# A change to a kernel

A Trainium2 kernel in raw Bass. Each change is traced through the code before it is run; then its result is given, and at the end why.

## The inputs

From the reference program:

~~~python
kernel_name = 'mk_recurrent_d1_jaxref_r8_78caa7'
~~~

The reference program's inputs, by name, type and shape:

~~~text
L0_attn_hidden_states: float32 [2, 1024, 512]
L0_attn_in_proj_w: float32 [10304, 512]
L0_attn_conv_weight: float32 [6144, 4]
L0_attn_conv_bias: float32 [6144]
L0_attn_dt_bias: float32 [64]
L0_attn_A_log: float32 [64]
L0_attn_D: float32 [64]
L0_attn_norm_weight: float32 [4096]
L0_attn_out_proj_w: float32 [512, 4096]
L0_ffn_lora_A: float32 [8, 16, 512]
L0_ffn_lora_B: float32 [8, 512, 16]
L0_ffn_W: float32 [512, 512]
L0_ffn_bias: float32 [512]
L0_ffn_lora_weights: float32 [8]
~~~

## The kernel

This version passes the check below. Parts that the changes do not touch are left out, as marked.

~~~python
from contextlib import ExitStack
import concourse.bass as bass
from concourse import mybir
F32 = mybir.dt.float32
F32R = mybir.dt.float32r
ALU = mybir.AluOpType
ACT = mybir.ActivationFunctionType
P = 128
BATCH, SEQ, DM = 2, 1024, 512
HEADS, HD, NS, GROUPS, TAPS = 64, 64, 128, 8, 4
INNER = HEADS * HD
GC = INNER // GROUPS
GH = HEADS // GROUPS
CONV = INNER + 2 * GROUPS * NS
KT = DM // P
XT = GC // P
MT = XT + 2
BLK = 512
NCH = SEQ // P
CPB = BLK // P
# ... lines 21 to 26 left out
NB = GROUPS * NBLK * BATCH
N = NB * CPB
TOK = BATCH * NCH
DRAIN = 2
CONV_AT, GATE_AT = 14, 20
STEPS = GATE_AT + CPB + 2
# ... lines 33 to 39 stand in the diff
        self.engine, self.passed = engine, {}
    def wait_ge(self, sem, n):
        if n > self.passed.get(sem.name, 0):
            self.passed[sem.name] = n
            self.engine.wait_ge(sem, n)
def batch(i):
    return i // (NCH * GROUPS)
def group(i):
    return i // NCH
def inner(i):
    return (NCH - 1) * (i // NCH) + min(i % NCH, NCH - 2) + 1
# ... lines 51 to 60 left out
def conv_no(nb, m):
    return nb * MT + tile_order(nb).index(m)
def conv_early(i):
    nb, r = i // CPB + 1, i % CPB
    return nb * MT + 2 * r - 1 if r and nb < NB else None
def conv_late(i):
    nb, r = i // CPB + 1, i % CPB
    return nb * MT + 2 * r if r < CPB - 1 and nb < NB else None
def taps_done(k):
    return (TAPS - 1) * (k + 1)
def tile_of(k):
    nb, at = divmod(k, MT)
# ... lines 73 to 86 left out
def heads_bc(ap, n=HD):
    return ap.unsqueeze(2).to_broadcast([P, GH, n])
def by_head(ap):
    return ap.rearrange("p (h c) -> p h c", h=GH)
def build(nc, hidden, w_in_t, conv_w, conv_b, dt_bias, a_log, d_skip, norm_w, w_out_t,
          lora_a, lora_b_t, w_ffn_t, ffn_bias, lora_w, out):
    ctx = ExitStack()
    with ctx:
        def sb(name, shape, dt=F32):
            return ctx.enter_context(nc.sbuf_tensor(name, shape, dt))
# ... lines 97 to 105 left out
        dskip_sb = sb("dskip_sb", [P, INNER // P])
# ... lines 107 to 113 left out
        wgate_hi = sb("wgate_hi", [P, KT, GC], F32R)
        wgate_lo = sb("wgate_lo", [P, KT, GC], F32R)
        wout_hi = sb("wout_hi", [P, XT, DM], F32R)
        wout_lo = sb("wout_lo", [P, XT, DM], F32R)
        stage = [sb(f"stage{i}", [P, KT * GC]) for i in range(2)]
# ... lines 119 to 127 stand in the diff
        cpre = [sb(f"cpre{i}", [P, GH, P]) for i in range(2)]
        ynt_hi = sb("ynt_hi", [P, XT, P], F32R)
        ynt_lo = sb("ynt_lo", [P, XT, P], F32R)
        state = [sb(f"state{i}", [NS, GC]) for i in range(2)]
# ... lines 132 to 135 left out
        eye8 = sb("eye8", [P, GH, P])
# ... lines 137 to 139 left out
        last = [sb(f"last{i}", [P, GH, 1]) for i in range(3)]
# ... lines 141 to 155 left out
        turned_x, ps_g = bank("turned_x"), bank("ps_g")
        ps_gate, ps_out, ps_y, ps_s = bank("ps_gate"), bank("ps_out"), bank("ps_y"), bank("ps_s")
        turned = [turned_x, ps_g]
        S = {name: sem(name) for name in """
            lora_par par eye loraw lora_b stat mv var half rstd norm turn_x hi lo
            wffn landed_ffn landed_dt mm_ffn ffn_wl ffn_wh ffn_lo biased ffn_copy ffn_act landed_bias ffn_st0 ffn_st1 ffn_st2 ffn_st3
            nega mm_dt z absz e u negc lnu ru cru dt da dexp zero estart dstart pfx mm_pt pt
            st_decays10 st_decays11 st_decays00 st_decays01 st_totals10 st_totals11 st_totals00 st_totals01
            st_prefix0 st_prefix1 landed_totals0 landed_totals1
            landed_stage0 landed_stage1 scaled hi_dt lo_dt hi_cx lo_cx hi_cbc lo_cbc hi_gate lo_gate
            hi_out lo_out
# ... lines 167 to 173 stand in the diff
        landed_x = [sem(f"landed_x{c}") for c in range(NCH)]
        landed_prefix = [sem(f"landed_prefix{c}") for c in range(NCH)]
        landed_stage = [S["landed_stage0"], S["landed_stage1"]]
        landed_decay = [S["landed_decay0"], S["landed_decay1"], S["landed_decay2"]]
# ... lines 178 to 182 left out
        landed_totals = [S["landed_totals0"], S["landed_totals1"]]
# ... lines 184 to 189 left out
        scratch = xc[1][:, :, :].rearrange("p m c -> p (m c)")
        lora_a_sb, lora_b_sb, lora_bs_sb, bias_sb = (scratch[:, i * DM:(i + 1) * DM] for i in range(4))
        room = xc[0][:, :, :].rearrange("p m c -> p (m c)")
        ffn_raw = room[:, 0:KT * DM].rearrange("p (t c) -> p t c", t=KT)
        dt_raw = room[:, KT * DM:KT * (DM + P)].rearrange("p (t c) -> p t c", t=KT)
        def in_cols(a, n):
            return w_in_t[:, a:a + n].rearrange("(t p) c -> p t c", p=P)
        def staged(at, cols):
# ... lines 198 to 204 stand in the diff
            return sgate[:, k % CPB, :, :] if k // CPB % 2 == 0 else sgate[:, :, k % CPB, :]
        def gate_bank(k):
            return ps_y if k < CPB and k % 2 == 0 else ps_gate
        def gate_of(m):
            return sgate[:, :, m % CPB, :] if m // CPB % 2 == 0 else sgate[:, m % CPB, :, :]
        def decay_room(i):
            if i in AHEAD:
                at = AHEAD.index(i)
                return stage[1][:, GH * P:] if at == 0 else stage[0][:, (at - 1) * GH * P:at * GH * P]
            return decay[i % 3][:, :]
        def last_room(i):
            return last[AHEAD.index(i)] if i in AHEAD else last[0]
        def decays_landed(i):
            return (landed_ahead[AHEAD.index(i)], 16) if i in AHEAD else (landed_decay[i % 3], 16 * (i // 3 + 1))
        def lasts(i):
            return (S["last_ahead"], AHEAD.index(i)) if i in AHEAD else (S["last"], inner(i))
        def scanned(i):
            return (S["scan_ahead"], AHEAD.index(i) + 1) if i in AHEAD else (S["scan"], i + 1)
        def y_bank(m):
            return ps_gate if m >= TAIL and (m - TAIL) % 2 == 0 else ps_y
# ... lines 225 to 228 left out
        def turns(ps):
            return ps[:, :].rearrange("p (t c) -> p t c", t=KT)
        def chunk_cols(c):
            return slice(c * P, (c + 1) * P)
        def block_cols(c):
            return chunk_cols(c % CPB)
# ... lines 235 to 249 left out
        def _(e):
# ... lines 251 to 262 left out
            def rate_totals(q):
                b, j = RATES[q]
                first = j * CPB
# ... lines 266 to 269 left out
                w.wait_ge(S["pt"], q + 1)
                e.dma_start(totals_d[b:b + 1, first:first + CPB],
                            prefix_dt[P - 1:P, first:first + CPB, 0:HEADS]).then_inc(st_totals[b, j], 16)
# ... lines 273 to 285 left out
            def fetch_conv_x(g):
                at = 0 if g == 0 else 1
# ... lines 288 to 419 left out
            for i in range(N + DRAIN):
                f = finished(i)
                g, at = divmod(i, NCH)
                left = BATCH * GROUPS - 1 - g
# ... lines 424 to 453 left out
            w.wait_ge(S["stored"], 16 * TOK)
# ... lines 455 to 458 left out
            for st in ffn_st:
                w.wait_ge(st, 16 * TOK // CPB)
# ... lines 461 to 463 left out
        def _(e):
            w = Waits(e)
            def split_hi(hi, raw, tiles, done):
                for t in tiles:
                    e.activation(hi[:, t, :], raw[:, t, :], ACT.Copy).then_inc(done, 1)
            def split_gate(g, tiles):
                w.wait_ge(landed_stage[0], 32 + 32 * g)
                for t in tiles:
                    w.wait_ge(S["mm_gate"], NCH * g - CPB + t + 1 if g > 0 else 0)
                    e.activation(wgate_hi[:, :, chunk_cols(t)], staged(0, GC)[:, :, chunk_cols(t)],
                                 ACT.Copy).then_inc(S["hi_gate"], 1)
# ... lines 475 to 481 left out
            def split_conv_bc(g, tiles):
# ... lines 483 to 485 left out
                split_hi(wconv_hi[:, :, GC:], staged(1, 2 * NS), tiles, S["hi_cbc"])
            def conv(k):
                nb, m, blk, tile = tile_of(k)
                ps, acc = ps_conv[k % 2], xc[nb % 2][:, m, :]
                tap = convw_sb[:, tile, TAPS - 1:TAPS]
                w.wait_ge(S["mm_conv"], k + 1)
                if blk == 0:
                    w.wait_ge(S["edge_sum"], (TAPS - 1) * (nb // NBLK))
                    e.activation(tails[:, m, :], ps[:, BLK - TAPS + 1:], ACT.Copy).then_inc(S["tail"], 1)
                w.wait_ge(S["par"], 128)
                if nb == 0:
                    w.wait_ge(S["ffn_wh"], KT)
                    w.wait_ge(S["ffn_lo"], KT)
                elif nb == 1:
# ... lines 500 to 506 stand in the diff
                    w.wait_ge(S["edge_sum"], (TAPS - 1) * (nb // NBLK + 1))
                    for c in range(first):
                        e.activation(acc[:, c:c + 1], ps[:, c:c + 1], ACT.Identity, bias=edge[:, m, c:c + 1], scale=tap)
                e.activation(acc[:, first:], ps[:, first:], ACT.Identity, bias=convb_sb[:, tile, 0:1],
                             scale=tap).then_inc(S["tap0"], 1)
            def silu(k):
                nb, m, blk, tile = tile_of(k)
                w.wait_ge(S["taps"], taps_done(k))
                e.activation(xc[nb % 2][:, m, :], xc[nb % 2][:, m, :], ACT.Silu).then_inc(S["silu"], 1)
            def rate(q, part):
                b, j = RATES[q]
                zs, es, us, ds = rate_rooms(q)
                if part == 0:
                    w.wait_ge(S["mm_dt"], q + 1)
                    w.wait_ge(S["par"], 128)
                    if q == 2:
                        w.wait_ge(S["pfx"], 1)
                    if q == 3:
                        w.wait_ge(S["turn_x"], TOK)
# ... lines 526 to 531 left out
                elif part == 2:
# ... lines 533 to 539 left out
                    e.activation(us, ds, ACT.Exp, scale=-1.0).then_inc(S["ru"], 1)
# ... lines 541 to 543 left out
                elif part == 5:
# ... lines 545 to 548 left out
                    e.activation(prefix_dt[:, j * CPB:(j + 1) * CPB, :],
                                 ps_s[:, :].rearrange("p (c i) -> p c i", i=P), ACT.Copy).then_inc(S["pt"], 1)
            def norm_hi(t):
# ... lines 552 to 557 left out
                e.activation(xn_hi[:, :, chunk_cols(c)], turns(ps), ACT.Copy).then_inc(S["hi"], 1)
            e.dma_start(loraw_sb[:, :], lora_w).then_inc(S["lora_par"], 16)
            for dst, src in [(dtb_sb[0:HEADS, :], dt_bias), (dtb_sb[HEADS:P, :], dt_bias),
# ... lines 561 to 563 left out
                e.dma_start(dst, src).then_inc(S["par"], 16)
            def gate_silu(k):
                w.wait_ge(S["mm_gate"], k + 1)
                w.wait_ge(S["yg"], k - CPB + 1 if k >= CPB else 0)
                if k < CPB:
                    w.wait_ge(ffn_st[k], 16 * TOK // CPB)
                e.activation(gate_slot(k), turns(gate_bank(k)), ACT.Silu).then_inc(S["sgate"], 1)
            for s in range(STEPS):
                if 1 <= s <= TOK:
                    norm_hi(s - 1)
                if s == 3:
                    w.wait_ge(S["landed_dt"], 32)
                    for t in range(KT):
                        e.activation(dt_hi[:, t, :], dt_raw[:, t, :], ACT.Copy).then_inc(S["hi_dt"], 1)
                    for t in range(KT):
                        w.wait_ge(S["ffn_wl"], t + 1)
                        e.activation(wout_hi[:, t, :], ffn_raw[:, t, :], ACT.Copy).then_inc(S["ffn_wh"], 1)
# ... lines 581 to 586 left out
                if t is not None:
                    w.wait_ge(S["mm_ffn"], KT + t + 1)
                    w.wait_ge(S["biased"], t - 1)
                    e.activation(ffn_room[t % 2][:, :], (ps_y if t % 2 == 0 else ps_gate)[:, :],
                                 ACT.Copy).then_inc(S["ffn_copy"], 1)
# ... lines 592 to 611 left out
            for i in range(N + DRAIN):
                m, u = i - 1, i - DRAIN
                g, at = divmod(i, NCH)
                left = BATCH * GROUPS - 1 - g
# ... lines 616 to 619 left out
                if i < N and at == 1:
                    w.wait_ge(S["scaled"], XT * (g + 1))
                    w.wait_ge(S["mm_ffn"], KT + TOK)
                    w.wait_ge(S["mm_out"], NCH * g)
                    split_hi(wout_hi, staged(0, DM), range(XT), S["hi_out"])
                if SCALED_DTX <= i < N:
                    w.wait_ge(S["mm_t"], i + 1)
                    w.wait_ge(landed_prefix[at], 32)
                    w.wait_ge(S["mm_in"], i - 1)
                    first = at * P + HEADS + g % GROUPS * GH
                    for h in range(GH - 1):
                        e.activation(dtx[i % 2][:, h * HD:(h + 1) * HD], turned_x[:, h * HD:(h + 1) * HD], ACT.Copy,
                                     scale=steps[:, first + h:first + h + 1])
                    e.activation(dtx[i % 2][:, (GH - 1) * HD:], turned_x[:, (GH - 1) * HD:], ACT.Copy,
                                 scale=steps[:, first + GH - 1:first + GH]).then_inc(S["dtx"], 1)
# ... lines 635 to 641 stand in the diff
                    w.wait_ge(S["half"], 2)
                    if i < N and at < NCH - 1:
# ... lines 644 to 649 stand in the diff
                    if m == 0:
                        w.wait_ge(S["mm_pt"], 2)
# ... lines 652 to 666 stand in the diff
                    w.wait_ge(S["yg"], m + 1)
                    w.wait_ge(S["mm_out"], m)
                    w.wait_ge(S["mm_dt"], len(RATES))
                    e.activation(ynt_hi[:, :, :], turns(y_bank(m)), ACT.Copy).then_inc(S["hi2"], 1)
                for k in gated(i):
                    gate_silu(k)
                if i < N:
                    if at == 3 and left:
                        split_gate(g + 1, (0, 1))
                    if at == 5 and left:
                        split_gate(g + 1, (2, 3))
                    if at == 0:
                        w.wait_ge(landed_stage[0], 48 + 32 * g)
                        w.wait_ge(S["par"], 128)
                        for t in range(XT):
                            tile = g % GROUPS * XT + t
                            e.activation(staged(0, DM)[:, t, :], staged(0, DM)[:, t, :], ACT.Copy,
                                         scale=normw_sb[:, tile:tile + 1]).then_inc(S["scaled"], 1)
# ... lines 685 to 696 left out
        def _(e):
            w = Waits(e)
            def stats_of(t):
# ... lines 700 to 706 left out
                e.tensor_scalar(rstd[:, c:c + 1], mean_var[:, c, 1:2], EPS, None, ALU.add).then_inc(S["var"], 1)
            def norm_apply(t):
# ... lines 709 to 711 left out
                e.tensor_scalar(buf, buf, mean_var[:, c, 0:1], rstd[:, c:c + 1], ALU.subtract,
                                ALU.mult).then_inc(S["norm"], 1)
            def norm_lo(t):
                b, c = token(t)
                cols = chunk_cols(c)
# ... lines 717 to 721 left out
                e.tensor_tensor(xn_lo[:, :, cols], turns(ps), xn_hi[:, :, cols].bitcast(F32),
                                ALU.subtract).then_inc(S["lo"], 1)
            def taps(k):
                nb, m, blk, tile = tile_of(k)
                ps, acc = ps_conv[k % 2], xc[nb % 2][:, m, :]
                w.wait_ge(S["tap0"], k + 1)
                for d in range(1, TAPS):
                    w.wait_ge(S["taps"], taps_done(k - 1) + d - 1 if d > 1 else 0)
                    e.scalar_tensor_tensor(acc[:, d:], ps[:, 0:BLK - d], convw_sb[:, tile, TAPS - 1 - d:TAPS - d],
                                           acc[:, d:], ALU.mult, ALU.add).then_inc(S["taps"], 1)
            def rate(q, part):
# ... lines 733 to 747 left out
                elif part == 3:
# ... lines 749 to 752 left out
                    e.tensor_tensor(ds, ds, es, ALU.subtract).then_inc(S["dt"], 1)
                    w.wait_ge(S["dt"], 2 * q + 1)
                    e.scalar_tensor_tensor(ds, zs, 0.0, ds, ALU.max, ALU.add).then_inc(S["dt"], 1)
                    w.wait_ge(S["dt"], 2 * q + 2)
                    w.wait_ge(S["nega"], 3)
                    e.tensor_scalar(us, ds, nega_sb[:, 0:1], EXP_ZERO, ALU.mult, ALU.max).then_inc(S["da"], 1)
                elif part == 4:
# ... lines 760 to 767 left out
                    e.tensor_tensor_scan(ds[heads, :], es[heads, :], zs[heads, :], 0.0, ALU.mult,
                                         ALU.add).then_inc(S["pfx"], 1)
            for s in range(STEPS):
# ... lines 771 to 776 left out
                if s == 1:
                    w.wait_ge(S["lora_par"], 16)
                    e.tensor_scalar(loraw_sb[:, :], loraw_sb[:, :], LORA_SCALE, None, ALU.mult).then_inc(S["loraw"], 1)
                    w.wait_ge(S["wffn"], 32)
                    w.wait_ge(S["loraw"], 1)
                    e.tensor_scalar(lora_bs_sb, lora_b_sb, loraw_sb[:, 0:1], None, ALU.mult).then_inc(S["lora_b"], 1)
                if s == 3:
                    w.wait_ge(S["landed_ffn"], 16)
                    for t in range(KT):
                        w.wait_ge(S["mm_ffn"], t + 1)
                        e.tensor_tensor(ffn_raw[:, t, :], ffn_raw[:, t, :], ps_conv[t % 2][:, :],
                                        ALU.add).then_inc(S["ffn_wl"], 1)
                if s == 4:
                    w.wait_ge(S["par"], 128)
                    e.tensor_scalar(nega_sb[:, :], nega_sb[:, :], A_LOG_MAX, None, ALU.min).then_inc(S["nega"], 1)
                if s == 6:
                    w.wait_ge(S["nega"], 2)
                    e.tensor_scalar(nega_sb[:, :], nega_sb[:, :], -1.0, None, ALU.mult).then_inc(S["nega"], 1)
# ... lines 795 to 802 left out
            def fin(f, sums):
# ... lines 804 to 807 left out
                e.tensor_tensor(acc, acc, factor, ALU.mult).then_inc(S["fin1"], 1)
                w.wait_ge(S["fin1"], f + 1)
                w.wait_ge(S["fin2"], f)
                e.tensor_tensor(acc, acc, addend, ALU.add).then_inc(S["fin2"], 1)
            def fin_in_place(u, f):
                acc = out_sum[:, f % NCH, :]
                w.wait_ge(S["osum"], u - NCH + 1)
                e.scalar_tensor_tensor(ps_out[:, :], ps_out[:, :], rstd_col[:, u % 2:u % 2 + 1], acc, ALU.mult,
                                       ALU.add).then_inc(S["osum"], 1)
            def fin_rest(u, f):
                acc = out_sum[:, f % NCH, :]
                factor, addend, _ = last_rooms(f)
                w.wait_ge(S["osum"], u + 1)
                w.wait_ge(S["ffn_act"], f + 1)
                e.tensor_tensor(ps_out[:, :], ps_out[:, :], factor, ALU.mult).then_inc(S["fin1"], 1)
# ... lines 823 to 828 stand in the diff
            def scan(i):
                d = decay_room(i)
                w.wait_ge(*decays_landed(i))
                w.wait_ge(S["eye"], 2)
                e.tensor_tensor_scan(d, d, eye8[:, :, :].rearrange("p h i -> p (h i)"), 0.0,
# ... lines 834 to 840 stand in the diff
                                    ALU.mult).then_inc(lasts(i)[0], 1)
            def mixing_matrix(i):
                u, d = i - DRAIN, decay_room(i)
                w.wait_ge(*scanned(i))
# ... lines 845 to 851 stand in the diff
                    w.wait_ge(S["last"], inner(TAIL))
                e.tensor_tensor(by_head(d), by_head(d), ps_g[:, P:2 * P].unsqueeze(1).to_broadcast([P, GH, P]),
                                ALU.mult).then_inc(S["M"], 1)
            for i in range(N + DRAIN):
                m, u = i - 1, i - DRAIN
# ... lines 857 to 862 stand in the diff
                    w.wait_ge(S["sdec"], decayed(m - 1) if m > 0 else 0)
                    if cm > 0:
                        e.tensor_tensor(new[:, :], ps_s[:, :], new[:, :], ALU.add).then_inc(S["state"], 1)
# ... lines 866 to 896 stand in the diff
                        w.wait_ge(S["mm_out"], u + 1)
                        w.wait_ge(S["rstd2"], u + 1)
                    if group(u) % GROUPS == 0:
                        if batch(u) > 0:
                            w.wait_ge(S["stored"], 16 * (u % NCH + 1))
                        e.tensor_scalar(acc, ps_out[:, :], scale, None, ALU.mult).then_inc(S["osum"], 1)
                    elif u == N - 1:
                        factor = last_rooms(TOK - 1)[0]
                        fin(TOK - 1, u - NCH + 1)
                        w.wait_ge(S["mm_out"], u + 1)
                        w.wait_ge(S["rstd2"], u + 1)
                        e.scalar_tensor_tensor(factor, ps_out[:, :], scale, factor, ALU.mult,
                                               ALU.mult).then_inc(S["last_out"], 1)
                        w.wait_ge(S["last_out"], 1)
                        w.wait_ge(S["fin2"], TOK)
                        e.tensor_tensor(acc, acc, factor, ALU.add).then_inc(S["osum"], 1)
                    elif finished(i) is not None and in_place(finished(i)):
                        fin_in_place(u, finished(i))
# ... lines 915 to 926 stand in the diff
                    e.tensor_tensor(ynt_lo[:, :, :], turns(y_bank(m)), ynt_hi[:, :, :].bitcast(F32),
                                    ALU.subtract).then_inc(S["lo2"], 1)
                f = finished(i)
                if f is not None and in_place(f):
# ... lines 931 to 933 left out
                if i < N and conv_early(i) is not None:
                    taps(conv_early(i))
                for k in {TAIL - 4: (N - 1,), TAIL - 2: (N - 3,), TAIL + 1: (N - 2,)}.get(i, ()):
                    scan(k)
        @block.gpsimd
        def _(e):
            w = Waits(e)
            def split_lo(lo, raw, hi, tiles, done):
                for t in tiles:
                    e.tensor_tensor(lo[:, t, :], raw[:, t, :], hi[:, t, :].bitcast(F32), ALU.subtract).then_inc(done, 1)
            def split_gate(g, tiles):
                for t in tiles:
                    cols = chunk_cols(t)
                    w.wait_ge(S["hi_gate"], XT * g + t + 1)
                    e.tensor_tensor(wgate_lo[:, :, cols], staged(0, GC)[:, :, cols], wgate_hi[:, :, cols].bitcast(F32),
                                    ALU.subtract).then_inc(S["lo_gate"], 1)
# ... lines 950 to 961 left out
            def edges(g):
# ... lines 963 to 965 left out
                w.wait_ge(S["par"], 128)
                for d in range(TAPS - 1, 0, -1):
                    w.wait_ge(S["edge_sum"], (TAPS - 1) * g + TAPS - 1 - d)
                    e.tensor_tensor(edge_in[:, :, 0:d], tails[:, :, TAPS - 1 - d:],
                                    convw_sb[:, tiles, TAPS - 1 - d:TAPS - d].to_broadcast([P, MT, d]),
                                    ALU.mult).then_inc(S["edge_in"], 1)
                    w.wait_ge(S["edge_in"], (TAPS - 1) * g + TAPS - d)
                    before = convb_sb[:, tiles, :].to_broadcast([P, MT, d]) if d == TAPS - 1 else edge[:, :, 0:d]
                    e.tensor_tensor(edge[:, :, 0:d], edge_in[:, :, 0:d], before,
                                    ALU.add).then_inc(S["edge_sum"], 1)
# ... lines 976 to 980 left out
            def fin_multiply(f):
# ... lines 982 to 984 left out
                w.wait_ge(S["osum"], (b * GROUPS + GROUPS - 1) * NCH + c + 1)
                w.wait_ge(S["ffn_act"], f + 1)
                e.tensor_tensor(acc, acc, factor, ALU.mult).then_inc(S["fin1"], 1)
            def fin_add(f):
# ... lines 989 to 991 left out
                e.tensor_tensor(acc, acc, last_rooms(f)[1], ALU.add).then_inc(S["fin2"], 1)
            e.memset(eye8[:, :, :], 0.0).then_inc(S["eye"], 1)
            w.wait_ge(S["eye"], 1)
            e.affine_select(out=eye8[:, :, :], in_=eye8[:, :, :], compare_op=ALU.not_equal, fill=1.0, base=0,
                            pattern=[[0, GH], [-1, P]], channel_multiplier=1).then_inc(S["eye"], 1)
# ... lines 997 to 999 left out
            for s in range(STEPS):
                if s < TOK:
                    norm_rstd(s)
                if s == 3:
                    for t in range(KT):
                        w.wait_ge(S["hi_dt"], t + 1)
                        e.tensor_tensor(dt_lo[:, t, :], dt_raw[:, t, :], dt_hi[:, t, :].bitcast(F32),
                                        ALU.subtract).then_inc(S["lo_dt"], 1)
# ... lines 1008 to 1013 left out
                if t is not None:
# ... lines 1015 to 1017 left out
                    e.tensor_tensor(ffn_out[t % CPB], ffn_room[t % 2][:, :], bias_sb, ALU.add).then_inc(S["biased"], 1)
# ... lines 1019 to 1024 left out
            def left_of_state(i):
                k = later(i) - 1
                w.wait_ge(landed_rows[k % 2], 16 * (k // 2 + 1))
                w.wait_ge(S["silu"], conv_no(i // CPB, XT + 1) + 1)
                e.tensor_tensor(cpre[k % 2][:, :, :], cpre[k % 2][:, :, :],
                                xc[i // CPB % 2][:, XT + 1, block_cols(i % NCH)].unsqueeze(1).to_broadcast(
                                    [P, GH, P]), ALU.mult).then_inc(S["cpre"], 1)
            for i in range(N + DRAIN):
                m, u = i - 1, i - DRAIN
                f = finished(i)
                if u >= 0:
                    col = slice(u % 2, u % 2 + 1)
                    w.wait_ge(S["var2"], u + 1)
                    w.wait_ge(S["osum"], u - 1)
                    e.tensor_tensor(rstd_col[:, col], mean_square[:, col], half[:, :], ALU.pow).then_inc(S["rstd2"], 1)
                if i < N:
                    g, at = divmod(i, NCH)
                    left = BATCH * GROUPS - 1 - g
                    if at == 1:
                        if g == 0:
                            w.wait_ge(S["last"], inner(i))
# ... lines 1046 to 1056 left out
                if 0 <= m < N:
                    bm, cm, gm = batch(m), m % NCH, group(m) % GROUPS
                    w.wait_ge(S["square"], m + 1)
                    e.tensor_tensor(square[:, 0:2 * P], square[:, 0:2 * P], square[:, 2 * P:], ALU.add).then_inc(S["sum1"], 1)
                    w.wait_ge(S["sum1"], m + 1)
                    w.wait_ge(S["mm_ssq"], m)
                    e.tensor_tensor(square_sum[:, :], square[:, 0:P], square[:, P:2 * P], ALU.add).then_inc(S["sum2"], 1)
                    if cm < NCH - 2:
                        new, dec = state[(group(m) + cm) % 2], state[(group(m) + cm + 1) % 2]
                        w.wait_ge(S["state"], inner(m))
                        if bm == 0:
                            w.wait_ge(S["pt"], 3 + (cm + 1) // CPB)
                            w.wait_ge(landed_totals[(cm + 1) // CPB], 16)
                        else:
                            w.wait_ge(landed_prefix[cm + 1], 32)
                        w.wait_ge(S["mm_in"], m + 1 if cm > 0 else m)
                        w.wait_ge(S["sdec"], decayed(m - 1) if m > 0 else 0)
# ... lines 1074 to 1088 stand in the diff
                    fin_multiply(f)
                    fin_add(f)
        @block.tensor
        def _(e):
            w = Waits(e)
            def halves(ps, a, b):
                e.matmul(ps[0:HD, :], a[:, 0:HD], b, start=True, stop=True, skip_group_check=True)
                return e.matmul(ps[HD:, :], a[:, HD:], b, start=True, stop=True, skip_group_check=True)
            def passes(ps, a, b, n, second, third, done):
                (a_hi, a_lo), (b_hi_, b_lo_) = a, b
                for t in range(n):
                    e.matmul(ps, a_hi(t), b_hi_(t), start=t == 0, stop=False)
                second()
                for t in range(n):
                    e.matmul(ps, a_lo(t), b_hi_(t), start=False, stop=False)
                third()
                for t in range(n - 1):
                    e.matmul(ps, a_hi(t), b_lo_(t), start=False, stop=False)
                e.matmul(ps, a_hi(n - 1), b_lo_(n - 1), start=False, stop=True).then_inc(done, 1)
# ... lines 1108 to 1120 left out
            def conv(k):
                nb, m, blk, tile = tile_of(k)
                g = nb // NBLK
                ready = NCH + (blk + 1) * CPB
                if m < XT:
                    w.wait_ge(S["hi_cx"], KT * (g + 1))
                else:
                    w.wait_ge(S["hi_cbc"], KT * (g + 1))
                w.wait_ge(S["hi"], ready)
                if nb >= NB // 2:
                    w.wait_ge(landed_xn[blk], 32 * CPB)
                def w_lo_ready():
                    w.wait_ge(S["lo_cx"] if m < XT else S["lo_cbc"], KT * (g + 1))
                def xn_lo_ready():
                    w.wait_ge(S["lo"], ready)
                w.wait_ge(S["taps"], taps_done(k - 2))
                passes(ps_conv[k % 2][:, :], weights(wconv_hi, wconv_lo, chunk_cols(m)),
                       xn_cols(slice(blk * BLK, (blk + 1) * BLK)), KT, w_lo_ready, xn_lo_ready, S["mm_conv"])
            def rate(q, part):
# ... lines 1140 to 1148 left out
                elif part == 5:
                    ds = rate_rooms(q)[3]
                    w.wait_ge(S["pfx"], q + 1)
                    w.wait_ge(S["pt"], q)
                    for i in range(CPB - 1):
                        e.transpose(ps_s[:, i * P:(i + 1) * P], ds[:, i * P:(i + 1) * P], eye)
                    e.transpose(ps_s[:, (CPB - 1) * P:], ds[:, (CPB - 1) * P:], eye).then_inc(S["mm_pt"], 1)
            def gate(k):
                t, blk, group_no = k % XT, k // XT % NBLK, k // NCH
                w.wait_ge(S["ffn_copy"], TOK if k > 0 else TOK - 1)
                w.wait_ge(S["sgate"], k if k > CPB else k - 1)
                w.wait_ge(S["hi_gate"], XT * group_no + t + 1)
                w.wait_ge(S["hi"], TOK if k >= XT else NCH + CPB)
                w.wait_ge(S["lo"], TOK if k >= XT else NCH + CPB)
                if k >= N // 2:
                    w.wait_ge(landed_xn[blk], 32 * CPB)
                passes(gate_bank(k)[:, :], weights(wgate_hi, wgate_lo, chunk_cols(t)),
                       xn_cols(slice(blk * BLK, (blk + 1) * BLK)), KT,
                       lambda: w.wait_ge(S["lo_gate"], XT * group_no + t + 1), lambda: None, S["mm_gate"])
            def turn_xc(i):
# ... lines 1169 to 1175 stand in the diff
                tr.then_inc(S["mm_t"], 1)
            for s in range(STEPS):
                if 1 <= s <= TOK:
                    turn_x(s - 1)
# ... lines 1180 to 1193 left out
                if t is not None:
# ... lines 1195 to 1198 left out
                    passes((ps_y if t % 2 == 0 else ps_gate)[:, :], xn_cols(chunk_cols(c)),
                           weights(wout_hi, wout_lo, slice(0, DM)), KT,
# ... lines 1201 to 1203 left out
                if s == GATE_AT + 2:
                    turn_xc(0)
                if s == GATE_AT + CPB - 1:
                    rate(3, 5)
            def sum_squares(u):
                w.wait_ge(S["eye"], 3)
                w.wait_ge(S["sum2"], u + 1)
                w.wait_ge(S["M"], min(u + DRAIN, N))
                halves(ps_g[:, 2 * P:2 * P + 1], square_sum[:, :], ones[:, :]).then_inc(S["mm_ssq"], 1)
            def yn_lo_ready(u):
# ... lines 1214 to 1219 stand in the diff
                w.wait_ge(S["osum"], u)
                f = finished(u + DRAIN - 1)
                if f is not None and in_place(f):
                    w.wait_ge(S["fin2"], f + 1)
                w.wait_ge(S["hi2"], u + 1)
                w.wait_ge(S["hi_out"], XT * (gu + 1))
                passes(ps_out[:, :], (lambda t: ynt_hi[:, t, :], lambda t: ynt_lo[:, t, :]),
                       weights(wout_hi, wout_lo, slice(0, DM)), XT, lambda: yn_lo_ready(u),
                       lambda: w.wait_ge(S["lo_out"], XT * (gu + 1)), S["mm_out"])
            for i in range(N + DRAIN):
                m, u = i - 1, i - DRAIN
                xb, cc = xc[i // CPB % 2], block_cols(i % NCH)
# ... lines 1232 to 1237 stand in the diff
                    w.wait_ge(S["sgate"], CPB - 1)
                    w.wait_ge(S["dtx"], m + 1)
                    w.wait_ge(S["lo2"], m if m < TAIL else m - 1)
                    if m >= TAIL:
                        w.wait_ge(S["sgate"], N)
                    if cm > 0:
                        w.wait_ge(S["state"], inner(m - 1))
                        w.wait_ge(S["cpre"], later(m))
                        before, c_left = state[(gm + cm - 1) % 2], cpre[(later(m) - 1) % 2]
                    for two in range(0, GH, 2):
                        for h in (two, two + 1):
                            y_h = y_bank(m)[h % 2 * HD:(h % 2 + 1) * HD, h // 2 * P:(h // 2 + 1) * P]
                            mixed = e.matmul(y_h, dx[:, h * HD:(h + 1) * HD], mx[:, h * P:(h + 1) * P], start=True,
                                             stop=cm == 0, skip_group_check=True)
                        if cm > 0:
                            for h in (two, two + 1):
                                y_h = y_bank(m)[h % 2 * HD:(h % 2 + 1) * HD, h // 2 * P:(h // 2 + 1) * P]
                                mixed = e.matmul(y_h, before[:, h * HD:(h + 1) * HD], c_left[:, h, :], start=False,
                                                 stop=True, skip_group_check=True)
                    mixed.then_inc(S["mm_in"], 1)
# ... lines 1258 to 1264 stand in the diff
                if 0 <= u < N - 1:
                    sum_squares(u)
                if i < N and i % NCH < NCH - 1:
                    w.wait_ge(S["silu"], conv_no(i // CPB, XT) + 1)
                    w.wait_ge(S["M"], i)
                    w.wait_ge(S["var2"], u if u >= 0 else 0)
                    w.wait_ge(S["lo"], TOK)
                    e.transpose(ps_g[:, 0:P], xb[:, XT, cc], eye).then_inc(S["mm_bt"], 1)
                if TAIL < i:
                    output(u)
                if i < N and conv_early(i) is not None:
# ... lines 1276 to 1294 stand in the diff
    import numpy as np
    import concourse.bacc as bacc
    from concourse.bass_utils import run_bass_kernel_spmd
    lay = np.ascontiguousarray
    def by_group(a):
        x, bc = a[:INNER // P].reshape(GROUPS, XT, P, -1), a[INNER // P:].reshape(2, GROUPS, P, -1).swapaxes(0, 1)
# ... lines 1301 to 1324 left out
~~~

## The check

Each version is built for the chip and then run in the instruction-level simulator with its race detector on. The run must end, and the outputs must be finite and agree with the reference within bounds. A version can fail by a data race, a semaphore race, a deadlock, NaN or inf, wrong values, a read of memory that it has not written, or a refusal by the build. The simulator fills memory that was never written with NaN and refuses most reads of bytes that still belong to an earlier tile.

## Change 1, to the kernel above

~~~diff
--- before.py
+++ after.py
@@ -33,7 +33,6 @@
 TURN = N // 2 - NCH + 1
 TAIL = N - CPB
 SCALED_DTX = N - 8
-SCALED_XW = N - 8
 AHEAD = (N - 1, N - 3, N - 2)
 class Waits:
     def __init__(self, engine):
@@ -119,9 +118,10 @@
         xc = [sb(f"xc{i}", [P, MT, BLK]) for i in range(2)]
         decay = [sb(f"decay{i}", [P, GH * P]) for i in range(3)]
         dtx = [sb(f"dtx{i}", [P, GC]) for i in range(2)]
-        skip = sb("skip", [P, GC])
-        xw = sb("xw", [P, GC])
-        b_tok = sb("b_tok", [P, NS])
+        xw_hi = sb("xw_hi", [P, GC], F32R)
+        xw_lo = sb("xw_lo", [P, GC], F32R)
+        b_hi = sb("b_hi", [P, NS], F32R)
+        b_lo = sb("b_lo", [P, NS], F32R)
         square = sb("square", [P, GC])
         square_sum = sb("square_sum", [P, P])
         sgate = sb("sgate", [P, CPB, CPB, P])
@@ -167,7 +167,7 @@
             mm_conv tap0 tail edge_in edge_sum taps silu
             landed_decay0 landed_decay1 landed_decay2 landed_ahead0 landed_ahead1 landed_ahead2 scan_ahead last_ahead
             landed_rows0 landed_rows1 st_rows10 st_rows11 st_rows00 st_rows01
-            mm_t dtx scan last xw mm_bt b_tok mm_g M skip cpre mm_gate sgate mm_in mm_u
+            mm_t dtx scan last xw_hi xw_lo mm_bt b_hi b_lo mm_g M cpre mm_gate sgate mm_in mm_u
             y state sdec square sum1 sum2 mm_ssq var2 rstd2 yg hi2 lo2 mm_out osum
             landed_io landed_io_apart st_xn0 st_xn1 st_xn2 st_xn3 landed_xn0 landed_xn1 fin1 fin2 last_out stored
             """.split()}
@@ -198,7 +198,7 @@
             return stage[at][:, 0:KT * cols].rearrange("p (t c) -> p t c", t=KT)
         def token(t):
             return 1 - t // NCH, t % NCH
-        ffn_room = [skip, xw]
+        ffn_room = dtx
         dt_hi, dt_lo = ynt_hi, ynt_lo
         ffn_out = [sgate[:, i, :, :].rearrange("p t i -> p (t i)") for i in range(CPB)]
         def gate_slot(k):
@@ -500,7 +500,7 @@
                     w.wait_ge(S["biased"], TOK)
                 else:
                     w.wait_ge(S["mm_in"], CPB * (nb - 1))
-                    w.wait_ge(S["skip"], CPB * (nb - 1))
+                    w.wait_ge(S["y"], CPB * (nb - 1))
                 first = 0
                 if blk:
                     first = TAPS - 1
@@ -635,7 +635,8 @@
                 if i < N and at < NCH - 1:
                     w.wait_ge(S["mm_bt"], inner(i))
                     w.wait_ge(S["mm_u"], inner(i) - 1)
-                    e.activation(b_tok[:, :], ps_g[:, 0:P], ACT.Copy).then_inc(S["b_tok"], 1)
+                    w.wait_ge(S["b_lo"], inner(i) - 1)
+                    e.activation(b_hi[:, :], ps_g[:, 0:P], ACT.Copy).then_inc(S["b_hi"], 1)
                 if u >= 0:
                     w.wait_ge(S["mm_ssq"], u + 1)
                     w.wait_ge(S["rstd2"], u - 1)
@@ -644,6 +645,17 @@
                         w.wait_ge(S["mm_bt"], inner(i))
                     e.activation(mean_square[:, u % 2:u % 2 + 1], ps_g[:, 2 * P:2 * P + 1], ACT.Identity, bias=eps[:, :],
                                  scale=1.0 / GC).then_inc(S["var2"], 1)
+                if i < N and at < NCH - 1:
+                    w.wait_ge(S["mm_t"], i + 1)
+                    w.wait_ge(*lasts(i))
+                    w.wait_ge(S["dtx"], i + 1)
+                    w.wait_ge(S["mm_u"], inner(i) - 1)
+                    w.wait_ge(S["xw_lo"], inner(i) - 1)
+                    for h in range(GH - 1):
+                        e.activation(xw_hi[:, h * HD:(h + 1) * HD], turned_x[:, h * HD:(h + 1) * HD], ACT.Copy,
+                                     scale=last_room(i)[:, h, 0:1])
+                    e.activation(xw_hi[:, (GH - 1) * HD:], turned_x[:, (GH - 1) * HD:], ACT.Copy,
+                                 scale=last_room(i)[:, GH - 1, 0:1]).then_inc(S["xw_hi"], 1)
                 if 0 <= m < N:
                     w.wait_ge(S["y"], m + 1)
                     w.wait_ge(S["sum2"], m)
@@ -652,15 +664,6 @@
                         w.wait_ge(S["dstart"], 2)
                         w.wait_ge(st_rows[1, 1], 16)
                     e.activation(square[:, :], y_bank(m)[:, :], ACT.Square).then_inc(S["square"], 1)
-                if SCALED_XW <= i < N - 1:
-                    w.wait_ge(S["mm_t"], i + 1)
-                    w.wait_ge(*lasts(i))
-                    w.wait_ge(S["mm_u"], inner(i) - 1)
-                    for h in range(GH - 1):
-                        e.activation(xw[:, h * HD:(h + 1) * HD], turned_x[:, h * HD:(h + 1) * HD], ACT.Copy,
-                                     scale=last_room(i)[:, h, 0:1])
-                    e.activation(xw[:, (GH - 1) * HD:], turned_x[:, (GH - 1) * HD:], ACT.Copy,
-                                 scale=last_room(i)[:, GH - 1, 0:1]).then_inc(S["xw"], 1)
                 if i < N and conv_early(i) is not None:
                     conv(conv_early(i))
                 if 0 <= m < N:
@@ -823,6 +826,27 @@
                 w.wait_ge(S["fin1"], f + 1)
                 w.wait_ge(S["fin2"], f)
                 e.tensor_tensor(acc, ps_out[:, :], addend, ALU.add).then_inc(S["fin2"], 1)
+            def add_skip(m):
+                xb, first = xc[m // CPB % 2], group(m) % GROUPS * XT
+                w.wait_ge(S["silu"], max(conv_no(m // CPB, t) for t in range(XT)) + 1)
+                w.wait_ge(S["par"], 128)
+                for t in range(XT):
+                    y_t = y_bank(m)[:, chunk_cols(t)]
+                    added = e.scalar_tensor_tensor(y_t, xb[:, t, block_cols(m % NCH)], dskip_sb[:, first + t:first + t + 1],
+                                                   y_t, ALU.mult, ALU.add)
+                added.then_inc(S["y"], 1)
+            def low_parts(i):
+                u = i - DRAIN
+                w.wait_ge(S["xw_hi"], inner(i))
+                w.wait_ge(S["mm_u"], inner(i) - 1)
+                for h in range(GH):
+                    cols = slice(h * HD, (h + 1) * HD)
+                    left = e.scalar_tensor_tensor(xw_lo[:, cols], turned_x[:, cols], last_room(i)[:, h, 0:1],
+                                                  xw_hi[:, cols].bitcast(F32), ALU.mult, ALU.subtract)
+                left.then_inc(S["xw_lo"], 1)
+                w.wait_ge(S["b_hi"], inner(i))
+                w.wait_ge(S["var2"], u + 1 if u >= 0 else 0)
+                e.tensor_tensor(b_lo[:, :], ps_g[:, 0:P], b_hi[:, :].bitcast(F32), ALU.subtract).then_inc(S["b_lo"], 1)
             def step_sizes(i):
                 g = group(i) % GROUPS
                 return prefix_dt[:, i % NCH, HEADS + g * GH:HEADS + (g + 1) * GH]
@@ -834,7 +858,8 @@
                                      ALU.mult, ALU.add).then_inc(scanned(i)[0], 1)
                 if i % NCH < NCH - 1:
                     w.wait_ge(*scanned(i))
-                    w.wait_ge(S["xw"], inner(i) - 1 if i <= TAIL else 0)
+                    w.wait_ge(S["xw_hi"], inner(i) - 1 if i <= TAIL else 0)
+                    w.wait_ge(S["xw_lo"], inner(i) - 1 if i <= TAIL else 0)
                     if i in AHEAD:
                         w.wait_ge(landed_prefix[i % NCH], 32)
                     e.tensor_tensor(last_room(i)[:, :, :], by_head(d)[:, :, P - 1:P], step_sizes(i).unsqueeze(2),
@@ -845,7 +870,7 @@
                 w.wait_ge(S["mm_g"], i + 1)
                 w.wait_ge(S["var2"], u + 1 if u >= 0 else 0)
                 if i % NCH < NCH - 1:
-                    w.wait_ge(S["b_tok"], inner(i))
+                    w.wait_ge(S["b_hi"], inner(i))
                 if i < N - 1:
                     w.wait_ge(*lasts(i))
                 else:
@@ -857,6 +882,22 @@
                 cm = m % NCH
                 if 0 <= m < N and conv_late(m) is not None:
                     taps(conv_late(m))
+                if i < N:
+                    b, c, g = batch(i), i % NCH, group(i) % GROUPS
+                    dx, step_size = dtx[i % 2], step_sizes(i)
+                    if b == 0:
+                        w.wait_ge(S["pt"], 3 + c // CPB)
+                        w.wait_ge(landed_totals[c // CPB], 16)
+                    else:
+                        w.wait_ge(landed_prefix[c], 32)
+                    if i <= TAIL:
+                        scan(i)
+                    if i < SCALED_DTX:
+                        w.wait_ge(S["mm_t"], i + 1)
+                        w.wait_ge(S["mm_in"], i - 1)
+                        w.wait_ge(S["biased"], TOK)
+                        e.tensor_tensor(by_head(dx[:, :]), by_head(turned_x[:, :]), heads_bc(step_size),
+                                        ALU.mult).then_inc(S["dtx"], 1)
                 if 0 <= m < N and cm < NCH - 1:
                     new = state[(group(m) + cm) % 2]
                     w.wait_ge(S["mm_u"], inner(m))
@@ -866,31 +907,17 @@
                     else:
                         w.wait_ge(S["mm_in"], m - 1)
                         e.tensor_copy(new[:, :], ps_s[:, :]).then_inc(S["state"], 1)
-                if i < N:
-                    b, c, g = batch(i), i % NCH, group(i) % GROUPS
-                    dx, step_size = dtx[i % 2], step_sizes(i)
-                    if b == 0:
-                        w.wait_ge(S["pt"], 3 + c // CPB)
-                        w.wait_ge(landed_totals[c // CPB], 16)
-                    else:
-                        w.wait_ge(landed_prefix[c], 32)
-                    if i < SCALED_DTX:
-                        w.wait_ge(S["mm_t"], i + 1)
-                        w.wait_ge(S["mm_in"], i - 1)
-                        e.tensor_tensor(by_head(dx[:, :]), by_head(turned_x[:, :]), heads_bc(step_size),
-                                        ALU.mult).then_inc(S["dtx"], 1)
-                    if i <= TAIL:
-                        scan(i)
-                    if c < NCH - 1 and i < SCALED_XW:
-                        w.wait_ge(S["last"], inner(i))
-                        w.wait_ge(S["biased"], TOK)
-                        w.wait_ge(S["mm_u"], inner(i) - 1)
-                        e.tensor_tensor(by_head(xw[:, :]), by_head(turned_x[:, :]),
-                                        last[0][:, :, :].to_broadcast([P, GH, HD]), ALU.mult).then_inc(S["xw"], 1)
                 if 0 <= m < N:
                     w.wait_ge(S["mm_in"], m + 1)
-                    w.wait_ge(S["skip"], m + 1)
-                    e.tensor_tensor(y_bank(m)[:, :], y_bank(m)[:, :], skip[:, :], ALU.add).then_inc(S["y"], 1)
+                    add_skip(m)
+                if i < N:
+                    mixing_matrix(i)
+                if 0 <= m < N:
+                    w.wait_ge(S["square"], m + 1)
+                    w.wait_ge(S["sgate"], m // CPB * CPB + CPB)
+                    e.tensor_tensor(turns(y_bank(m)), turns(y_bank(m)), gate_of(m), ALU.mult).then_inc(S["yg"], 1)
+                if i < N and i % NCH < NCH - 1:
+                    low_parts(i)
                 if u >= 0:
                     acc, scale = out_sum[:, u % NCH, :], rstd_col[:, u % 2:u % 2 + 1]
                     if u < N - 1:
@@ -915,12 +942,6 @@
                     else:
                         w.wait_ge(S["osum"], u - NCH + 1)
                         e.scalar_tensor_tensor(acc, ps_out[:, :], scale, acc, ALU.mult, ALU.add).then_inc(S["osum"], 1)
-                if 0 <= m < N:
-                    w.wait_ge(S["square"], m + 1)
-                    w.wait_ge(S["sgate"], m // CPB * CPB + CPB)
-                    e.tensor_tensor(turns(y_bank(m)), turns(y_bank(m)), gate_of(m), ALU.mult).then_inc(S["yg"], 1)
-                if i < N:
-                    mixing_matrix(i)
                 if 0 <= m < N:
                     w.wait_ge(S["hi2"], m + 1)
                     w.wait_ge(S["mm_out"], m)
@@ -1074,15 +1095,6 @@
                         first = (cm + 1) * HEADS + gm * GH
                         e.tensor_tensor(by_head(dec[:, :]), by_head(new[:, :]), heads_bc(total_bc[:, first:first + GH]),
                                         ALU.mult).then_inc(S["sdec"], 1)
-                if i < N:
-                    nb, gi = i // CPB, group(i) % GROUPS
-                    w.wait_ge(S["silu"], max(conv_no(nb, t) for t in range(XT)) + 1)
-                    w.wait_ge(S["par"], 128)
-                    w.wait_ge(S["y"], i)
-                    w.wait_ge(S["biased"], TOK)
-                    e.tensor_tensor(turns(skip), xc[nb % 2][:, 0:XT, block_cols(i % NCH)],
-                                    dskip_sb[:, gi * XT:(gi + 1) * XT].unsqueeze(2).to_broadcast([P, XT, P]),
-                                    ALU.mult).then_inc(S["skip"], 1)
                 if i < N and i % NCH == 0:
                     edges(group(i))
                 if f is not None and not on_vector(f):
@@ -1169,7 +1181,8 @@
                 nb = i // CPB
                 w.wait_ge(S["lo"], TOK - 1)
                 w.wait_ge(S["dtx"], i)
-                w.wait_ge(S["xw"], inner(i - 1) if i > 0 else 0)
+                w.wait_ge(S["xw_hi"], inner(i - 1) if i > 0 else 0)
+                w.wait_ge(S["xw_lo"], inner(i - 1) if i > 0 else 0)
                 for t in range(XT):
                     w.wait_ge(S["silu"], conv_no(nb, t) + 1)
                     tr = e.transpose(turned_x[:, t * P:(t + 1) * P], xc[nb % 2][:, t, block_cols(i % NCH)], eye)
@@ -1214,6 +1227,14 @@
                 if u == N - 1:
                     sum_squares(u)
                 w.wait_ge(S["lo2"], u + 1)
+            def state_product(m):
+                w.wait_ge(S["pt"], 3 if m < 3 else 4)
+                w.wait_ge(S["b_hi"], inner(m))
+                w.wait_ge(S["xw_hi"], inner(m))
+                w.wait_ge(S["state"], inner(m) - 1)
+                passes(ps_s[:, :], (lambda t: b_hi[:, :], lambda t: b_lo[:, :]),
+                       (lambda t: xw_hi[:, :], lambda t: xw_lo[:, :]), 1,
+                       lambda: w.wait_ge(S["b_lo"], inner(m)), lambda: w.wait_ge(S["xw_lo"], inner(m)), S["mm_u"])
             def output(u):
                 gu = group(u)
                 w.wait_ge(S["z"], len(RATES))
@@ -1232,6 +1253,10 @@
                 cm, gm = m % NCH, group(m)
                 if 0 <= u and i <= TAIL:
                     output(u)
+                if 0 <= m < N and cm < NCH - 1:
+                    state_product(m)
+                if 0 < i < N:
+                    turn_xc(i)
                 if 0 <= m < N:
                     mx, dx = decay_room(m), dtx[m % 2]
                     w.wait_ge(S["M"], m + 1)
@@ -1258,7 +1283,8 @@
                 if i < N:
                     w.wait_ge(S["silu"], max(conv_no(i // CPB, t) for t in (XT, XT + 1)) + 1)
                     w.wait_ge(S["var2"], u if u >= 0 else 0)
-                    w.wait_ge(S["b_tok"], inner(m) if m >= 0 else 0)
+                    w.wait_ge(S["b_hi"], inner(m) if m >= 0 else 0)
+                    w.wait_ge(S["b_lo"], inner(m) if m >= 0 else 0)
                     w.wait_ge(S["M"], i)
                     w.wait_ge(S["lo"], TOK)
                     halves(ps_g[:, P:2 * P], xb[:, XT, cc], xb[:, XT + 1, cc]).then_inc(S["mm_g"], 1)
@@ -1276,19 +1302,8 @@
                     conv(conv_early(i))
                 for k in gated(i):
                     gate(k)
-                late_first = i < N and conv_early(i) is None and conv_late(i) is not None
-                if late_first:
+                if i < N and conv_late(i) is not None:
                     conv(conv_late(i))
-                if i < N and i % NCH < NCH - 1:
-                    w.wait_ge(S["pt"], 3 if i < 3 else 4)
-                    w.wait_ge(S["b_tok"], inner(i))
-                    w.wait_ge(S["xw"], inner(i))
-                    w.wait_ge(S["state"], inner(m) if m >= 0 else 0)
-                    e.matmul(ps_s[:, :], b_tok[:, :], xw[:, :], start=True, stop=True).then_inc(S["mm_u"], 1)
-                if i < N and conv_late(i) is not None and not late_first:
-                    conv(conv_late(i))
-                if i + 1 < N:
-                    turn_xc(i + 1)
 def kernel(L0_attn_hidden_states, L0_attn_in_proj_w, L0_attn_conv_weight, L0_attn_conv_bias, L0_attn_dt_bias,
            L0_attn_A_log, L0_attn_D, L0_attn_norm_weight, L0_attn_out_proj_w, L0_ffn_lora_A, L0_ffn_lora_B,
            L0_ffn_W, L0_ffn_bias, L0_ffn_lora_weights):
~~~

### Trace

1. Hunks in order.
- `SCALED_XW` is dropped.
- `skip`, `xw`, `b_tok` give way to `xw_hi`, `xw_lo`, `b_hi`, `b_lo`, all F32R, and the semaphores are renamed to match.
- `ffn_room` becomes `dtx`.
- ScalarE conv waits on `y` instead of `skip`. ScalarE writes `b_hi` and, for every non-final chunk, `xw_hi`.
- VectorE gains `add_skip` and `low_parts`; `scan` and `dtx` move before the state update; `mixing_matrix` and the `yg` multiply move before `osum`.
- GpSimd loses the skip product.
- TensorE gets `state_product(m)` and `turn_xc(i)` near the head of trip i; the old tail products are gone.

2. Names and sizes. Removed: 2048+2048+512 = 4608 bytes per partition. Added: 2048+2048+512+512 = 5120. Growth is 512 bytes; the full total cannot be formed from the printed lines. No printed line still reads `skip`, `xw` or `b_tok`.

3. `ffn_room = dtx`: both are two [128, 512] F32 buffers. Could `dtx(0)` overwrite a room GpSimd still reads? VectorE now waits `S["biased"], TOK` before its first `dtx` write, and the ScalarE write begins only at N-8, after `mm_t` and `mm_in`. `rate_rooms` is left out, so its buffers stay unjudged. The old `dtx` write waited for no rate buffer beyond `pt` and `landed_totals`, or `landed_prefix` in the second batch.

4. `turned_x`, trip i=5. TensorE `turn_xc(5)` waits `dtx`≥5, `xw_hi`≥5 and `xw_lo`≥5, so the three readers of chunk 4 have ended. VectorE then reads for `dtx(5)`. ScalarE reads for `xw_hi` after `w.wait_ge(S["dtx"], i + 1)` = 6, and VectorE reads for `xw_lo` after `xw_hi`≥6. So ScalarE and VectorE never share the bank. At i=8, inner(7)=7: chunk 7 has no xw reader and `dtx`≥8 covers it. From N-8 on, `dtx` is written on ScalarE in queue order ahead of `xw_hi`.

5. `ps_g`, trip 5. `mm_g(5)` waits `M`≥5, `b_hi`≥5, `b_lo`≥5 and `var2`≥3. Then come ssq(3) and the B transpose. ScalarE copies `b_hi` after `mm_bt`≥6, then does `var2(3)`. VectorE M(5) waits `mm_g`≥6, `var2`≥4, `b_hi`≥6; `b_lo(5)` follows. Can ScalarE's next read meet `b_lo(5)`? It needs `mm_bt` or `mm_ssq` of trip 6, both behind `mm_g(6)`, which waits `b_lo`≥6. On trip 7 there is no transpose; `var2(5)` waits ssq(5), behind `mm_g(7)`, and M(7) waits `var2`≥6. At i=N the last `b_lo`, N-2, was covered by `mm_g(N-1)`. No bank × quadrant meeting is left, which is what the Trainium skill's PSUM page asks.

6. Reuse of the split operands. `b_hi` is rewritten after `mm_u`≥inner(i)-1 and `b_lo`≥inner(i)-1, covering TensorE and VectorE readers. `xw_hi` has the same pair. `low_parts` waits `mm_u` before writing either low part. `last[0]` is rewritten by `scan(i)` only after both `xw_hi` and `xw_lo` reach inner(i)-1; AHEAD chunks use `last[1]` and `last[2]`. VectorE reading its own `last` is covered, because `mixing_matrix(i)` waits `lasts(i)` first.

7. `state_product` arithmetic, with n=1: `b_hi·xw_hi` with start, `b_lo·xw_hi` after the `b_lo` wait, and `b_hi·xw_lo` with stop after the `xw_lo` wait. The middle `range(0)` is empty. All operands are F32R, and the dropped low×low term is tiny. `ps_s` is rewritten only after `state`≥inner(m)-1. The `pt` threshold now tests m<3, the same chunk index that i<3 tested for the product before. In `low_parts`, one input is PSUM (`turned_x`) and the other SBUF, so VectorE takes one PSUM tensor input.

8. `add_skip`: tile t sits in columns t·128, partitions holding channels, and the y layout places head h at half h%2 and column block h//2. The scalar is `dskip_sb[:, first + t]`, with first = group%8·4, as before. Output is F32 to PSUM. Only the fourth instruction increments `y`; VectorE is strict FIFO. Squares wait `y`≥m+1, and `yg` waits `square`≥m+1, which also orders VectorE's own read of y.

9. Overwrite of `xc`. Block nb waits `y`≥4(nb-1). Readers of block nb-2 on VectorE end at index 4(nb-1)-1, hence that exact count. TensorE transposes and Gram products for those chunks precede the `mm_in` counted by the other wait. `add_skip` waits for silu and `par` itself.

10. Is there a cycle? Middle trip i=5, m=4, u=3.
- TensorE: output(3) needs `hi2`, `lo2`, `osum` from trip 4. state_product(4) needs the low parts of trip 4 and `state`≥4. turn_xc(5) follows, then mix(4) with `M`≥5, `dtx`≥5.
- VectorE: scan(5), dtx(5) after turn_xc(5), state(4) after `mm_u`, add_skip(4) after mix(4), M(5), yg(4), low_parts(5), osum(3), lo2(4).
- ScalarE: `b_hi(5)`, `var2(3)`, `xw_hi(5)`, square(4), ynt_hi(4). `xw_hi` needs only VectorE's earlier `dtx(5)`; square needs add_skip; low_parts needs `xw_hi`.
- GpSimd: rstd2(3) after `var2(3)`; sums after square; `sdec` after state and mix.
All arrows run forward.

11. First trips: at i=0, turn_xc(0) stands in the preamble, dtx(0), M(0) and low_parts(0) follow, and state_product(0) runs at i=1. Conv late at i=4 needs `y`≥4, add_skip(3) of trip 4, while its taps come at VectorE trip 5. Last trips: for i>TAIL, output(u) follows the transpose, mix(m) asks only `lo2`≥m-1, and osum(u) lies behind M(i), which does not need output(u). At i=N, ssq(N-2) waits `M`≥N, already reached. At N+1 output(N-1) itself issues the last ssq.

12. State buffers. At m=8 the copy writes `state[1]`, last read by mix(6), and the wait is `mm_in`≥7, which covers index 6. For cm>0 the in-place add follows `sdec`, and mix(m) waits `state`≥inner(m-1), one trip earlier. GpSimd `edges` loses only the skip product before it; `edges` opens with left-out lines, and earlier GpSimd waits on `square` already lie behind the older convs.

13. Weighing. No fault was found in printed lines. The riskiest new access is VectorE's late read of `turned_x` and `ps_g` for the low parts. It is closed by `w.wait_ge(S["xw_lo"], inner(i - 1) if i > 0 else 0)` in `turn_xc` and by the `b_lo` wait before `mm_g`. Residual doubt lies in unseen preamble users of `dtx` and in the space total. The forecast is a pass.

Verdict before the run: it passes the check (chance of passing: 82 in 100).

### Result

The version passed the check.

## Why change 1 passed

A near version failed with a data race:

~~~text
PsumBankConflict: PSUM bank conflict (core 0): Activation READ(turned_x) and the earlier DVE READ(turned_x) both use PSUM bank 2, partitions 0-31, and nothing orders them: the earlier instruction is DVE instruction #153 and engine Activation is only synchronized with DVE instructions through #152.
Prior Instruction I-6212 : DVE TensorTensor wait:S[s_biased]>=16 out=[dt.float32@dtx0_set:[[512, 128], [1, 512]]] in=[dt.float32@turned_x_set:[[512, 128], [1, 512]], dt.float32@prefix_dt_set+64:[[1024, 128], [1, 8], [0, 64]]] op=AluOpType.mult  update:S[s_dtx]++1
[cut]
~~~

From that version to this one:

~~~diff
--- before.py
+++ after.py
@@ -649,4 +649,5 @@
                     w.wait_ge(S["mm_t"], i + 1)
                     w.wait_ge(*lasts(i))
+                    w.wait_ge(S["dtx"], i + 1)
                     w.wait_ge(S["mm_u"], inner(i) - 1)
                     w.wait_ge(S["xw_lo"], inner(i) - 1)
~~~

The weakest place is `turned_x`. VectorE reads it for `dtx(i)`, and ScalarE now reads it for `xw_hi` on every non-final chunk.

The change moves `scan(i)` ahead of the `dtx` multiply. `w.wait_ge(*lasts(i))` therefore shows only that `last` is written, not that the `dtx` read issued after it has ended. Before the change, `dtx` preceded `scan(i)`. ScalarE's `xw` block also ran only from N-8, where ScalarE wrote `dtx` itself.

The line that keeps the order is `w.wait_ge(S["dtx"], i + 1)` before the `xw_hi` activations. The near version lacks just that line. Its message names a ScalarE read of `turned_x` against I-6212, the VectorE multiply that updates `S[s_dtx]`, in PSUM bank 2. ScalarE was synchronized through VectorE #152, likely the `last` multiply, while the read is #153.

The rule is in both the message and the Trainium skill's PSUM page: two engines on one bank and quadrant conflict, even read against read. VectorE's later read is ordered by `w.wait_ge(S["xw_hi"], inner(i))`, and the next transpose by the `xw_hi` and `xw_lo` waits in `turn_xc`.

On a chip. No chip run of this version is shown, and a pass in the simulator leaves that open.

The trace in hindsight. The forecast was right. Step 4 decided it: it quotes `w.wait_ge(S["dtx"], i + 1)` and puts ScalarE's read after VectorE's, the very pair that the near version's message reports. Step 13 ranked the later low-part reads as riskiest and did not name this pair again. The pass settles, for the simulator, the doubts left open in steps 2, 3 and 13 about space and preamble users of `dtx`. Step 3 left `rate_rooms` unjudged, and step 12's remark on `edges` rested partly on left-out lines.

To carry over. When a reorder moves one engine's PSUM read behind the increment that another engine waits on, check that the second engine also waits for that read before touching the same bank, even if both only read.
